# A change to a kernel

A Trainium2 kernel in Tile. Each change is traced through the code before it is run; then its result is given, and at the end why.

## The inputs

From the reference program:

~~~python
kernel_name = 'mk_decoder_preln_d4_seqx_r8_7ec63b'
~~~

The reference program's inputs, by name, type and shape:

~~~text
x: float32 [1, 1024, 128]
ctx_1024: float32 [1, 6404, 128]
mask_BxS2_bf1: bool [1, 6404]
mask_Bx1x1xS2_ik0: int32 [1, 1, 1, 6404]
L0_attn_W_Q: float32 [128, 128]
L0_attn_W_K: float32 [128, 128]
L0_attn_W_V: float32 [128, 128]
L0_attn_W_O: float32 [128, 128]
L0_xattn_Wq: float32 [128, 1024]
L0_xattn_bq: float32 [1024]
L0_xattn_Wk: float32 [128, 1024]
L0_xattn_bk: float32 [1024]
L0_xattn_Wv: float32 [128, 1024]
L0_xattn_bv: float32 [1024]
L0_xattn_Wo: float32 [1024, 128]
L0_xattn_bo: float32 [128]
L0_ffn_w1_w: float32 [512, 128]
L0_ffn_w1_s: float32 [512]
L0_ffn_w2_w: float32 [512, 128]
L0_ffn_w2_s: float32 [512]
L0_ffn_h1_w: float32 [512, 512]
L0_ffn_h1_s: float32 [512]
L0_ffn_h2_w: float32 [512, 512]
L0_ffn_h2_s: float32 [512]
L0_ffn_w3_w: float32 [128, 512]
L0_ffn_w3_s: float32 [128]
L1_attn_Wq: float32 [128, 1024]
L1_attn_bq: float32 [1024]
L1_attn_Wk: float32 [128, 1024]
L1_attn_bk: float32 [1024]
L1_attn_Wv: float32 [128, 1024]
L1_attn_bv: float32 [1024]
L1_attn_Wo: float32 [1024, 128]
L1_attn_bo: float32 [128]
L1_xattn_Wq: float32 [128, 128]
L1_xattn_Wkv: float32 [128, 256]
L1_ffn_W1: float32 [512, 128]
L1_ffn_b1: float32 [512]
L1_ffn_W2: float32 [128, 512]
L1_ffn_b2: float32 [128]
L2_attn_W_in: float32 [192, 128]
L2_attn_W_gate: float32 [192, 128]
L2_attn_conv_w: float32 [192, 1, 4]
L2_attn_conv_b: float32 [192]
L2_attn_W_out: float32 [128, 192]
L2_attn_rg_in_w: float32 [192, 192]
L2_attn_rg_in_b: float32 [192]
L2_attn_rg_gate_w: float32 [192, 192]
L2_attn_rg_gate_b: float32 [192]
L2_attn_forget_lambda: float32 [192]
L2_attn_mlp_gate_w: float32 [192, 128]
L2_attn_mlp_up_w: float32 [192, 128]
L2_attn_mlp_down_w: float32 [128, 192]
L2_attn_norm1_w: float32 [128]
L2_attn_norm2_w: float32 [128]
L2_xattn_Wq: float32 [128, 128]
L2_xattn_Wk: float32 [128, 128]
L2_xattn_Wv: float32 [128, 128]
L2_xattn_Wo: float32 [128, 128]
L2_ffn_sim_matrix: float32 [128, 16]
L2_ffn_gates: float32 [16]
L2_ffn_q_proj: float32 [16, 128, 128]
L2_ffn_k_proj: float32 [16, 128, 128]
L2_ffn_v_proj: float32 [16, 128, 128]
L2_ffn_o_proj: float32 [16, 128, 128]
L3_attn_W_Q: float32 [8, 16, 16]
L3_attn_W_K: float32 [8, 16, 16]
L3_attn_W_V: float32 [8, 16, 16]
L3_attn_W_G: float32 [128, 128]
L3_attn_W_O: float32 [128, 128]
L3_attn_gn_weight: float32 [128]
L3_attn_gn_bias: float32 [128]
L3_xattn_Wq: float32 [128, 128]
L3_xattn_bq: float32 [128]
L3_xattn_Wk: float32 [128, 128]
L3_xattn_bk: float32 [128]
L3_xattn_Wv: float32 [128, 128]
L3_xattn_bv: float32 [128]
L3_xattn_Wo: float32 [128, 128]
L3_xattn_bo: float32 [128]
L3_ffn_gate: float32 [128, 8]
L3_ffn_experts_w1: float32 [8, 128, 512]
L3_ffn_experts_w2: float32 [8, 512, 128]
L3_ffn_experts_w3: float32 [8, 128, 512]
~~~

## The kernel

This version passes the check below. Parts that the changes do not touch are left out, as marked.

~~~python
import math
from contextlib import ExitStack
import numpy as np
import concourse.bass as bass
import concourse.tile as tile
from concourse import mybir
from concourse.masks import make_identity, make_causal_mask
F32 = mybir.dt.float32
BF16 = mybir.dt.bfloat16
I32 = mybir.dt.int32
U8 = mybir.dt.uint8
AF = mybir.ActivationFunctionType
ALU = mybir.AluOpType
AX = mybir.AxisListType
PSUM = bass.MemoryType.PSUM
P = 128
S = 1024
NT = S // P
D = 128
NK = 6404
NKT = (NK + P - 1) // P
BANK = 512
# ... lines 23 to 144 left out
def _interleave(*gens):
    gens = list(gens)
    while gens:
        for it in list(gens):
            try:
                next(it)
            except StopIteration:
                gens.remove(it)
def _run(gen):
    for _ in gen:
        pass
class Decoder:
    def __init__(self, ctx, tc, I):
# ... lines 158 to 166 left out
        self.ident = b.tile([P, P], F32, name="ident")
        make_identity(nc, self.ident)
# ... lines 169 to 200 left out
    def matmul(self, *a, **k):
        return self.tc.keep_in_program_order(self.nc.tensor.matmul(*a, **k))
# ... lines 203 to 209 left out
        return ps.tile([P, BANK], F32, tag="m", name="m")
    def transposed(self, ps, dst, src, scale=None):
        nc = self.nc
        for h in range(2):
            m = self.m(ps)
            for i in range(4):
                nc.tensor.transpose(m[:, i * P:(i + 1) * P], src[:, 4 * h + i, :], self.ident)
            o = dst[:, h * BANK:(h + 1) * BANK]
            if scale is None:
# ... lines 219 to 236 left out
    def rmsnormed(self, out, src, tmp):
# ... lines 238 to 240 left out
        nc.vector.tensor_reduce(rs, tmp, AX.X, ALU.add)
# ... lines 242 to 247 left out
    def add_product(self, ps, pairs):
        nc = self.nc
        for h in range(2):
            m = self.m(ps)
            for i in range(4):
                t = 4 * h + i
                for n, (l, r) in enumerate(pairs):
# ... lines 255 to 258 left out
    def hidden(self, ps, w, src):
        for h in range(2):
            m = self.m(ps)
            for n, (a, b) in enumerate(zip(w, src)):
                self.nc.tensor.matmul(m[:a.shape[1], :], lhsT=a, rhs=b[:, h * BANK:(h + 1) * BANK],
                                      start=n == 0, stop=n == len(w) - 1)
            yield h, slice(h * BANK, (h + 1) * BANK), m
    def small_out(self, ps, pool, o, w):
        oT = pool.tile([P, S], F32, tag="ofT", name="ofT", bufs=1)
        self.transposed(ps, oT, o)
        self.add_product(ps, [(oT, w)])
    def rotated(self, ps, pool, out, w, ws, cos, sin, scale=None):
# ... lines 271 to 273 left out
        for o, wt, tab in ((a, w, cos), (b, ws, sin)):
            for _, hs, m in self.hidden(ps, [wt], [self.xT]):
                if scale is None:
# ... lines 277 to 279 left out
        for h in range(2):
            hs = slice(h * BANK, (h + 1) * BANK)
# ... lines 282 to 288 left out
    def wide_attention(self, ps, pool, qT, kT, v, nk, take, fill=iter(())):
        nc = self.nc
        nkt, nch = (nk + P - 1) // P, (nk + BANK - 1) // BANK
        mpad = pool.tile([P, 4, P], F32, tag="mpad", name="mpad", bufs=1)
        nc.gpsimd.memset(mpad, 0.0)
# ... lines 294 to 296 left out
        def maxima(h, neg):
            mx = pool.tile([P, 4, nch], F32, tag="mx", name="mx")
            for c in range(nch):
                a, b = c * BANK, min((c + 1) * BANK, nk)
                for t in range(4):
                    q0 = h * BANK + t * P
                    m = self.m(ps)
                    nc.tensor.matmul(m[:, :b - a], lhsT=qT[:, q0:q0 + P], rhs=kT[:, a:b], start=True, stop=True)
                    nc.vector.tensor_reduce(mx[:, t, c:c + 1], m[:, :b - a], AX.X, ALU.max)
                    yield
            r = pool.tile([P, 4], F32, tag="r", name="r")
            part = pool.tile([P, 4], BF16, tag="part", name="part")
            nc.vector.tensor_reduce(r, mx, AX.X, ALU.max, negate=True)
            for i in range(3):
                nc.vector.tensor_copy(part, r)
                nc.vector.tensor_copy(mpad[:, :, i], part)
                if i < 2:
                    nc.vector.tensor_tensor(r, r, part, ALU.subtract)
            m = self.m(ps)
            for t in range(4):
                nc.tensor.transpose(m[:, t * P:(t + 1) * P], mpad[:, t, :], self.ident)
            part3 = pool.tile([P, BANK], BF16, tag="neg3", name="neg3", bufs=1)
            nc.vector.tensor_copy(part3, m)
            m = self.m(ps)
            nc.tensor.matmul(m, lhsT=three, rhs=part3, start=True, stop=True)
            nc.scalar.copy(neg, m)
        negs = [pool.tile([P, BANK], F32, tag="neg", name="neg") for _ in range(2)]
        for _ in maxima(0, negs[0]):
            next(fill, None)
        _run(fill)
        for h in range(2):
            hs = slice(h * BANK, (h + 1) * BANK)
            beside = maxima(1, negs[1]) if h == 0 else iter(())
            acc = ps.tile([P, BANK], F32, tag="acc", name="acc")
            tot = pool.tile([P, BANK], F32, tag="tot", name="tot")
            late = []
            def values(t, n, p):
                nc.tensor.matmul(acc, lhsT=v[:n, t, :], rhs=p[:n, :], start=t == 0, stop=t == nkt - 1)
            for t in range(nkt):
                n = min(P, nk - t * P)
# ... lines 337 to 340 left out
                nc.scalar.activation(p[:n, :], p[:n, :], AF.Exp)
# ... lines 342 to 345 left out
                next(beside, None)
                late.append((t, n, p))
                if len(late) > 1:
                    values(*late.pop(0))
            values(*late.pop(0))
            _run(beside)
            oT = pool.tile([P, BANK], F32, tag="oT", name="oT")
            self.copy(oT, acc)
            d, m = self.m(ps), self.m(ps)
            for i in range(4):
                cs = slice(i * P, (i + 1) * P)
                nc.tensor.matmul(d[:, i:i + 1], lhsT=tot[:, cs], rhs=self.ones[:, 0:1], start=True, stop=True)
                nc.tensor.transpose(m[:, cs], oT[:, cs], self.ident)
# ... lines 359 to 362 left out
    def l0_attn(self):
# ... lines 364 to 371 left out
        with tc.tile_pool(name="a", bufs=2) as pool:
            v = pool.tile([P, NT, 16, 9], F32, tag="v", name="v", bufs=1)
            nc.gpsimd.memset(v[:, :, :, 8:9], 1.0)
            mpad = pool.tile([P, 2, 4, P], F32, tag="mpad", name="mpad", bufs=1)
            nc.gpsimd.memset(mpad, 0.0)
# ... lines 377 to 379 left out
            causal = pool.tile([P, 2, P], BF16, tag="causal", name="causal", bufs=1)
            nc.vector.tensor_copy(causal[:, 0, :], cmask[:, 0, :])
            nc.vector.tensor_copy(causal[:, 1, :], self.ident)
            kPs = [[pool.tile([P, S], BF16, tag=f"kP{i}{k}", name="kP", bufs=1) for k in range(2)] for i in range(4)]
            qPs = [[pool.tile([P, S], BF16, tag=f"qP{i}{k}", name="qP", bufs=1) for k in range(2)] for i in range(4)]
            with tc.tile_pool(name="a0", bufs=2) as pool0, tc.tile_pool(name="a0_ps", bufs=2, space=PSUM) as ps0:
                ps = _Psum(ps0, m=8)
                for d, i, src in ((qd, 6, self.eps[:, 2:3]), (qd, 7, self.eps[:, 2:3]), (kd, 6, self.eps[:, 2:3]),
                                  (kd, 7, self.cols[:, C_THREE:C_THREE + 1])):
                    f = pool0.tile([P, BANK], BF16, tag="bar", name="fill")
# ... lines 390 to 392 left out
                cos, sin = self.tables(pool0, "c_rope")
                self.layernorm(ps)
                for d, c, which, scale in ((kd, 256, self.KPART, None),
                                           (qd, 0, self.QPART, float(np.float32(1.0) / np.sqrt(np.float32(8.0))))):
                    r = pool0.tile([P, S], F32, tag="r", name="r")
                    self.rotated(ps, pool0, r, w[:, c:c + 128], w[:, c + 128:c + 256], cos, sin, scale)
                    for h in range(2):
                        hs = slice(h * BANK, (h + 1) * BANK)
                        self.split(pool0, r[:, hs], d, which, hs.start, hs.stop)
                for g in range(4):
                    self.pairs_read(kPs[g], kd, g, S)
                    self.pairs_read(qPs[g], qd, g, S)
                for t0 in range(0, NT, 4):
                    m = self.m(ps)
                    for i in range(4):
                        t = t0 + i
                        nc.tensor.matmul(m[:, i * P:(i + 1) * P], lhsT=self.xT[:, t * P:(t + 1) * P], rhs=wv, start=True, stop=True)
                    nc.scalar.copy(v[:, t0:t0 + 4, :, 0:8], m.rearrange("p (t h r) -> p t h r", h=16, r=8))
                rows, self.keep0 = self.key_mask(ps, kept, "mask0", U8)
                steps = self.keys_left_out(ps, pool, self.keep0, rows)
# ... lines 413 to 429 stand in the diff
                self.small_out(_Psum(ps0, m=8), pool2, o, wo)
    def key_mask(self, ps, pool, name, dt):
        nc = self.nc
        raw = pool.tile([NKT, self.I[name].shape[1]], I32, tag="raw", name="raw", bufs=1)
        nc.sync.dma_start(out=raw, in_=self.I[name])
        rows = pool.tile([NKT, P], F32, tag="rows", name="rows", bufs=1)
        nc.vector.tensor_scalar(rows, raw.bitcast(dt), 0.0, None, ALU.not_equal)
        m = self.m(ps)
        nc.tensor.transpose(m[:, :NKT], rows, self.ident[:NKT, :NKT])
        keep = pool.tile([P, NKT], F32, tag="keep", name="keep", bufs=1)
        nc.vector.tensor_copy(keep, m[:, :NKT])
        nc.vector.tensor_scalar(rows, rows, 0.0, NEG, ALU.is_equal, ALU.mult)
        return rows, keep
    def mask_row(self, out, rows, t0=0, n=NK):
        nc, full = self.nc, n // P
        if full:
# ... lines 446 to 448 left out
    def keys_left_out(self, ps, pool, keep, rows):
# ... lines 450 to 457 left out
        nc.vector.tensor_reduce(cnt[:, 0:1], keep, AX.X, ALU.add)
# ... lines 459 to 465 left out
        def steps(ps):
            for i, (a, b) in enumerate(cuts):
                nc.vector.tensor_tensor_reduce(self.ctxT[:, a:b], self.ctxT[:, a:b], kept[:, a:b], 1.0, 0.0, ALU.mult, ALU.add,
                                               part[:, i:i + 1])
                yield
            nc.vector.tensor_reduce(mean[:, 0:1], part, AX.X, ALU.add)
            nc.vector.tensor_scalar(mean[:, 0:1], mean[:, 0:1], cnt[:, 0:1], None, ALU.mult)
            nc.vector.tensor_scalar(mean[:, 1:2], mean[:, 0:1], -1.0, None, ALU.mult)
            yield
            for a, b in cuts:
                g = pool.tile([P, BANK], F32, tag="other", name="other", bufs=2)
                nc.scalar.activation(g[:, :b - a], kept[:, a:b], AF.Identity, bias=mean[:, 0:1], scale=mean[:, 1:2])
                nc.gpsimd.tensor_tensor(self.ctxT[:, a:b], self.ctxT[:, a:b], g[:, :b - a], ALU.add)
                yield
            for a, b in cuts:
                m = ps.tile([P, BANK], F32, tag="s", name="s")
                self.matmul(m[:, :b - a], lhsT=w[:, 1024:1152], rhs=self.ctxT[:, a:b], start=True, stop=True)
                nc.scalar.activation(kT[:, a:b], m[:, :b - a], AF.Identity, bias=w[:, 2056:2057])
                yield
        return steps
    def l0_xattn(self):
# ... lines 487 to 490 left out
        chunks = (NK + BANK - 1) // BANK
        with tc.tile_pool(name="b", bufs=2) as pool, ExitStack() as banks:
            first = ExitStack()
            ps = _Psum(first.enter_context(tc.tile_pool(name="b0_ps", bufs=2, space=PSUM)), m=2, m2=3)
# ... lines 495 to 502 left out
            mpad = pool.tile([P, 4, P], F32, tag="mpad", name="mpad", bufs=1)
            nc.gpsimd.memset(mpad, 0.0)
# ... lines 505 to 512 left out
            def keys_of(p):
                hs_ = slice(p * P, (p + 1) * P)
                qT = pool.tile([P, S], F32, tag="qT", name="qT")
                kT = other if p % 2 else self.kT0
                def steps():
                    for _, hs, m in self.hidden(ps, [wq[:, hs_]], [self.xT]):
                        nc.vector.tensor_scalar(qT[:, hs], m, bq[:, p:p + 1], 0.125, ALU.add, ALU.mult)
                    for c in range(chunks if p else 0):
                        a, b = c * BANK, min((c + 1) * BANK, NK)
                        m = self.m(ps)
                        nc.tensor.matmul(m[:, :b - a], lhsT=wk[:, hs_], rhs=self.ctxT[:, a:b], start=True, stop=True)
                        nc.scalar.activation(kT[:, a:b], m[:, :b - a], AF.Identity, bias=bk[:, p:p + 1])
                        yield
                return qT, kT, steps()
            def maxima(qT, kT, fill, hf, neg, every):
                mx = pool.tile([P, 4, 2, 13], F32, tag="mx", name="mx")
                if fill:
                    next(fill, None)
                for c in range(chunks):
                    if fill:
                        next(fill, None)
                    a, b = c * BANK, min((c + 1) * BANK, NK)
                    for t in range(4):
                        q0 = hf * BANK + t * P
                        m = ps.tile([P, 2, BANK], F32, tag="m2", name="m2")
                        for j in range(2):
                            r = slice(64 * j, 64 * j + 64)
                            nc.tensor.matmul(m[:, j, :b - a], lhsT=qT[r, q0:q0 + P], rhs=kT[r, a:b], start=True, stop=True)
                        tc.keep_in_program_order(nc.vector.tensor_reduce(mx[:, t, :, c:c + 1], m[:, :, :b - a], AX.X, ALU.max))
                        yield
                r = pool.tile([P, 4, 2], F32, tag="r", name="r", bufs=1)
                part = pool.tile([P, 4, 2], BF16, tag="part", name="part", bufs=1)
                nc.vector.tensor_reduce(r, mx, AX.X, ALU.max, negate=True)
                mp = mpad.rearrange("p t (j r) -> p t j r", r=64)
                for i in range(3):
                    nc.vector.tensor_copy(part, r)
                    nc.vector.tensor_copy(mp[:, :, :, i], part)
                    if i < 2:
                        nc.vector.tensor_tensor(r, r, part, ALU.subtract)
                m = self.m(ps)
                for t in range(4):
                    nc.tensor.transpose(m[:, t * P:(t + 1) * P], mpad[:, t, :], self.ident)
                nc.vector.tensor_copy(neg, m)
                m = ps.tile([P, 2, BANK], F32, tag="m2", name="m2")
                for j in range(2):
                    h = slice(64 * j, 64 * j + 64)
                    nc.tensor.matmul(m[:, j, :], lhsT=three[h, :], rhs=neg[h, :], start=True, stop=True)
                nc.scalar.copy(every, m)
            def fill_values(v, p, t0):
                ts = range(t0, min(t0 + 4, NKT))
                m = self.m(ps)
                for i, t in enumerate(ts):
# ... lines 565 to 572 left out
            def core(p, hf, qT, kT, neg, every, v, beside, before):
                hs = slice(hf * BANK, (hf + 1) * BANK)
                acc = ps.tile([P, BANK], F32, tag="acc", name="acc")
                tot = pool.tile([P, 2, BANK], F32, tag="tot", name="tot")
                late = []
                def values():
                    for t, n, pr in late:
# ... lines 580 to 582 left out
                    late.clear()
                if hf == 0 and p:
                    fill_values(v, p, 0)
                for t0 in range(0, NKT, 2):
                    new = []
                    for t in range(t0, min(t0 + 2, NKT)):
                        n = min(P, NK - t * P)
                        s = ps.tile([P, 2, BANK], F32, tag="s", name="s")
                        for j in range(2):
                            r = slice(64 * j, 64 * j + 64)
# ... lines 593 to 595 left out
                    for t, n, s in new:
                        pr = pool.tile([P, 2, BANK], F32, tag="p", name="p", bufs=4)
                        tc.keep_in_program_order(nc.vector.tensor_tensor(pr[:n], s[:n], every[:n], ALU.add))
                        nc.scalar.activation(pr[:n], pr[:n], AF.Exp, bias=drop[:n, t:t + 1], scale=keep[:n, t:t + 1])
                        ps_.append((t, n, pr))
                        if t == t0:
                            next(beside, None)
# ... lines 603 to 608 left out
                    late += ps_
                    if hf == 0 and p and t0 % 4 == 0 and t0 + 4 < NKT:
                        fill_values(v, p, t0 + 4)
                    if t0 + 2 < NKT:
                        next(beside, None)
# ... lines 614 to 616 left out
                oT = pool.tile([P, BANK], F32, tag="oT", name="oT", bufs=1)
                nc.vector.tensor_copy(oT, acc)
                def end():
# ... lines 620 to 626 left out
                    m2 = ps.tile([P, 2, BANK], F32, tag="m2", name="m2")
                    ms = [m2[:, 0, :], m2[:, 1, :]]
                    for t in range(4):
                        for j in range(2):
                            r = slice(64 * j, 64 * j + 64)
                            nc.tensor.matmul(ms[j][:, t * P:(t + 1) * P], lhsT=oT[r, t * P:(t + 1) * P],
# ... lines 633 to 638 left out
                _run(beside)
                return end
            def next_max(n, now):
                if n == 16:
                    return None, iter(())
                neg = pool.tile([P, BANK], BF16, tag="neg", name="neg")
                every = pool.tile([P, 2, BANK], F32, tag="every", name="every")
                qT, kT, fill = now[:2] + (None,) if n % 2 else keys_of(n // 2)
                return (qT, kT, neg, every), maxima(qT, kT, fill, n % 2, neg, every)
            cur, steps = next_max(0, None)
            v = pool.tile([P, NKT, P], F32, tag="v", name="v", bufs=1)
            for i, _ in enumerate(steps):
# ... lines 651 to 653 left out
            ps = _Psum(banks.enter_context(tc.tile_pool(name="b_ps", bufs=2, space=PSUM)), m=1, m2=1, s=2, acc=1)
            end = None
            for n in range(16):
                if n % 2 == 0 and n:
                    v = pool.tile([P, NKT, P], F32, tag="v", name="v", bufs=1)
                nxt, steps = next_max(n + 1, cur)
                end = core(n // 2, n % 2, *cur, v, steps, end)
# ... lines 661 to 665 left out
    def l0_ffn(self):
# ... lines 667 to 670 left out
        with tc.tile_pool(name="f", bufs=2) as pool, tc.tile_pool(name="f_ps", bufs=2, space=PSUM) as ps0:
# ... lines 672 to 674 left out
            for c in range(4):
                cs = slice(c * P, (c + 1) * P)
                a, b = self.hidden(ps, [w1[:, cs]], [self.xT]), self.hidden(ps, [w1[:, 512:1024][:, cs]], [self.xT])
                for (_, hs, ma), (_, _, mb) in zip(a, b):
# ... lines 679 to 682 left out
            for k, w in ((2, w2), (3, w3)):
                dst = pool.tile([P, 4, S], F32, tag="h", name="hn")
                for c in range(4):
                    for _, hs, m in self.hidden(ps, [w[:, i * 512 + c * P:i * 512 + (c + 1) * P] for i in range(4)],
# ... lines 687 to 701 left out
    def l1_attn(self):
# ... lines 703 to 707 left out
        with tc.tile_pool(name="c", bufs=2) as pool, tc.tile_pool(name="c_ps", bufs=2, space=PSUM) as ps0:
# ... lines 709 to 717 left out
            def all_values():
                for hf in range(2):
                    hs = slice(hf * BANK, (hf + 1) * BANK)
# ... lines 721 to 725 left out
            def projected(p):
                cs = slice(p * P, (p + 1) * P)
                qT = pool.tile([P, S], F32, tag="qT", name="qT")
                kT = pool.tile([P, S], F32, tag="kT", name="kT")
                for o, w, b in ((kT, wk, bk), (qT, wq, bq)):
                    for _, hs, m in self.hidden(ps, [w[:, cs]], [self.xT]):
                        nc.scalar.activation(o[:, hs], m, AF.Relu, bias=b[:, p:p + 1])
                k = pool.tile([P, NT, P], F32, tag="k", name="k")
                for hf in range(2):
                    m = self.m(ps)
                    for i in range(4):
                        t = 4 * hf + i
                        nc.tensor.transpose(m[:, i * P:(i + 1) * P], kT[:, t * P:(t + 1) * P], self.ident)
                    nc.scalar.copy(k[:, 4 * hf:4 * hf + 4, :].rearrange("p t d -> p (t d)"), m)
                qs = []
                for i, tb in enumerate(turn):
# ... lines 742 to 745 left out
            def summed(p, k):
                vt = pool.tile([P, NT, 2, 2, VW], F32, tag="vt", name="vt")
                for i, tb in enumerate(turn_tok):
# ... lines 749 to 771 left out
            def core(p, qT, kT, qs, st):
                o = pool.tile([P, NT, 2, 64], F32, tag="o", name="o")
                prs = []
                for t0 in range(0, NT, 4):
                    ss = [self.m(ps), self.m(ps)]
                    for i in range(4):
                        ts = slice((t0 + i) * P, (t0 + i + 1) * P)
                        for j, m in enumerate(ss):
                            r = slice(64 * j, 64 * j + 64)
# ... lines 781 to 787 left out
                for t0 in range(0, NT, 4):
                    ms = [self.m(ps), self.m(ps)]
                    for i in range(4):
                        t, at = t0 + i, slice(i * VW, (i + 1) * VW)
                        for j, m in enumerate(ms):
                            nc.tensor.matmul(m[:, at], lhsT=prs[t0 // 2 + j][:, i, :], rhs=v[:, t, 2 * p + j, :],
                                             start=True, stop=t == 0)
                        for c in range(2 if t else 0):
                            for j, m in enumerate(ms):
                                r = slice(64 * j, 64 * j + 64)
                                nc.tensor.matmul(m[:, at], lhsT=qs[c][r, t * P:(t + 1) * P],
                                                 rhs=st[r, t - 1, c * VW:(c + 1) * VW], start=False, stop=c == 1)
                    for j, m in enumerate(ms):
# ... lines 801 to 806 left out
            def onto(p, o):
                oT = pool.tile([P, S], F32, tag="oT", name="oT")
                for hf in range(2):
                    m = self.m(ps)
                    for i in range(4):
                        nc.tensor.transpose(m[:, i * P:(i + 1) * P], o[:, 4 * hf + i].rearrange("p j d -> p (j d)"), self.ident)
                    nc.scalar.copy(oT[:, hf * BANK:(hf + 1) * BANK], m)
                for t in range(NT):
                    nc.tensor.matmul(acc[:, t * P:(t + 1) * P], lhsT=oT[:, t * P:(t + 1) * P], rhs=w3[:, p * P:(p + 1) * P],
# ... lines 816 to 820 left out
            for p in range(8):
                nxt = projected(p + 1) if p < 7 else None
                if o is not None:
# ... lines 824 to 831 left out
    def l1_xattn(self):
        nc, tc = self.nc, self.tc
        w = self.weights("D1")
        with tc.tile_pool(name="d", bufs=2) as pool, tc.tile_pool(name="d_ps", bufs=2, space=PSUM) as ps0:
# ... lines 836 to 845 left out
            for _, hs, m in self.hidden(ps, [w[:, :128]], [self.xT]):
                nc.vector.tensor_scalar(qT[:, hs], m, 1.0 / math.sqrt(128.0), None, ALU.mult)
            def fill():
                for t0 in range(0, NKT, 4):
                    m = self.m(ps)
                    ts = range(t0, min(t0 + 4, NKT))
                    for i, t in enumerate(ts):
# ... lines 853 to 860 left out
                    yield
# ... lines 862 to 864 left out
    def l1_ffn(self):
        nc, tc = self.nc, self.tc
        w = self.weights("G1", "G_b2")
        with tc.tile_pool(name="g", bufs=2) as pool, tc.tile_pool(name="g_ps", bufs=2, space=PSUM) as ps0:
            ps = _Psum(ps0, m=8)
            wt = pool.tile([P, 2, 512], F32, tag="wt", name="wt", bufs=1)
            for i in range(2):
                src = w[:, 512 * i:512 * i + 512]
                tot = pool.tile([P, 1], F32, tag="tot", name="tot")
                nc.vector.tensor_reduce(tot, src, AX.X, ALU.add, apply_absolute_value=True)
# ... lines 875 to 889 left out
            for c in range(4):
                for _, hs, m in self.hidden(ps, [wt[:, 0, c * P:(c + 1) * P]], [self.xT]):
                    nc.scalar.activation(hid[:, c, hs], m, AF.Gelu, bias=w[:, 1024 + c:1025 + c])
            self.add_product(ps, [(hid[:, c, :], wt[:, 1, c * P:(c + 1) * P]) for c in range(4)])
    def l2_attn(self):
# ... lines 895 to 900 left out
        with tc.tile_pool(name="h", bufs=1) as pool, tc.tile_pool(name="h_ps", bufs=2, space=PSUM) as ps0:
# ... lines 902 to 906 left out
            def beside(n):
                for _ in range(n):
                    next(keys, None)
# ... lines 910 to 913 left out
            nc.scalar.activation(y, y, AF.Exp)
# ... lines 915 to 925 left out
            beside(2)
            self.normalised(self.xn, self.x)
            beside(2)
# ... lines 929 to 935 left out
            for c in range(2):
                cs = slice(96 * c, 96 * c + 96)
# ... lines 938 to 941 left out
            beside(1)
# ... lines 943 to 951 left out
            for c in range(2):
                for o, wt, bias in ((ig, wri, bi), (al, wrg, bg)):
                    for _, hs, m in self.hidden(ps, [wt[:, 192 * i + 96 * c:192 * i + 96 * c + 96] for i in range(2)],
                                                [u[:, i, :] for i in range(2)]):
                        nc.scalar.activation(o[:, c, hs], m[:96, :], AF.Sigmoid, bias=bias[:, c:c + 1])
            for c in range(2):
                nc.scalar.activation(al[:, c, :], al[:, c, :], AF.Exp, scale=sp[:, c:c + 1])
            beside(2)
# ... lines 960 to 968 left out
            beside(3)
# ... lines 970 to 984 left out
            for c in range(2):
                cs = slice(96 * c, 96 * c + 96)
                for _, hs, m in self.hidden(ps, [wmg[:, cs]], [self.xT]):
                    nc.scalar.activation(gate[:, c, hs], m[:96, :], AF.Gelu)
                for _, hs, m in self.hidden(ps, [wmu[:, cs]], [self.xT]):
# ... lines 990 to 992 left out
    def split(self, pool, src, dst, which, a, b):
# ... lines 994 to 1001 left out
        for i, k in enumerate(which):
            nc.sync.dma_start(out=dst[:, i, a:b], in_=p[k][:, :n])
    def split_keys(self, ps, pool, w, kd, bk=None, mask=None):
        nc = self.nc
        if mask is not None:
            rows, keep = self.key_mask(ps, pool, mask, I32)
            some = self.some
            nc.vector.tensor_reduce(some[:, 0:1], keep, AX.X, ALU.add)
# ... lines 1010 to 1018 left out
            yield
        for c in range((NK + BANK - 1) // BANK):
# ... lines 1021 to 1025 left out
            if bk is None:
# ... lines 1027 to 1030 left out
            yield
            if mask is not None:
# ... lines 1033 to 1040 left out
                yield
    def all_values(self, ps, v, w, copy):
        nc = self.nc
        for t0 in range(0, NKT, 4):
            m = self.m(ps)
            ts = range(t0, min(t0 + 4, NKT))
            for i, t in enumerate(ts):
                n = min(P, NK - t * P)
                nc.tensor.matmul(m[:n, i * P:(i + 1) * P], lhsT=self.ctxT[:, t * P:t * P + n], rhs=w, start=True, stop=True)
            full = sum((t + 1) * P <= NK for t in ts)
            for lo, cnt, n in ((0, full, P), (full, len(ts) - full, NK % P)):
                if cnt:
                    copy(v[:n, t0 + lo:t0 + lo + cnt, :, 0:8],
                         m[:n, lo * P:(lo + cnt) * P].rearrange("p (t h r) -> p t h r", h=16, r=8))
            yield
    def pairs_read(self, tiles, src, g, n):
        step = 4 * BANK
        for a in range(0, n, step):
            b = min(a + step, n)
# ... lines 1060 to 1086 stand in the diff
        nc.vector.tensor_reduce(r, mx, AX.X, ALU.max, negate=True)
        mp = mpad.rearrange("p a t (j r) -> p t a j r", r=64)
        for i in range(3):
            nc.vector.tensor_copy(part, r)
# ... lines 1091 to 1109 stand in the diff
        def values(t, n, off, ws):
            for j in range(4):
                matmul(acc[32 * j:32 * j + v.shape[3], off:], lhsT=v[:n, t, 4 * g + j, :], rhs=ws[j][:n, :BANK - off],
                       start=t == 0, stop=t == nkt - 1, tile_position=(0, 32 * j))
        for t in range(nkt):
            n = min(P, nk - t * P)
# ... lines 1116 to 1122 stand in the diff
                if wide:
                    both = ps.tile([P, 2, BANK], F32, tag="s", name="s")
                    p2 = pool.tile([P, 2, BANK], F32, tag="p", name="p", bufs=5)
                    ss, pp = [both[:, 0, :], both[:, 1, :]], [p2[:, 0, :], p2[:, 1, :]]
                else:
                    ss = [ps.tile([P, BANK], F32, tag="s", name="s") for _ in range(2)]
                    pp = [pool.tile([P, BANK], F32, tag="p", name="p", bufs=10) for _ in range(2)]
                for j in range(2):
                    r = slice(64 * j, 64 * j + rows)
                    matmul(ss[j][:n, :w], lhsT=kP[pair][r, t * P:t * P + n], rhs=qP[pair][r, hs], start=True, stop=not diag)
                if diag:
                    for j in range(2):
                        matmul(ss[j][:, :P], lhsT=causal[:, 0, :], rhs=causal[:, 1, :], start=False, stop=True)
                if wide:
                    nc.scalar.activation(p2[:n], both[:n], func)
                else:
# ... lines 1139 to 1156 stand in the diff
        m = ps.tile([P, 2, BANK], F32, tag="m2", name="m2")[:, 0, :] if "m2" in ps.bufs else self.m(ps)
        for i in range(4):
            nc.tensor.transpose(m[:, i * P:(i + 1) * P], oT[:, i * P:(i + 1) * P], self.ident)
        mv = m.rearrange("p (t j r) -> p t j r", t=4, r=32)
        rd = pool.tile([P, 4, 4], F32, tag="rd", name="rd")
        nc.vector.reciprocal(rd, mv[:, :, :, 8])
        ov = o[:, 4 * h:4 * h + 4, 32 * g:32 * g + 32].rearrange("p t (j r) -> p t j r", r=8)
        nc.vector.tensor_tensor(ov, mv[:, :, :, 0:8], rd[:, :, :, None].to_broadcast([P, 4, 4, 8]), ALU.mult)
    def l2_xattn(self):
        nc, tc = self.nc, self.tc
        w, kd = self.wx, self.kd2
        wx = self.w3
        nc.sync.dma_start(out=wx[:, 0:514], in_=self.I["X1"])
        for i, k in enumerate(("X_bv", "X_bo")):
            nc.sync.dma_start(out=wx[:, 514 + 128 * i:642 + 128 * i], in_=self.I[k].partition_broadcast(P))
        self.kd3 = self.dram.tile([P, 8, NK], BF16, name="kd3")
        qd = self.dram.tile([P, 6, S], BF16, name="qd2")
        with tc.tile_pool(name="e", bufs=2) as pool, tc.tile_pool(name="e_ps", bufs=2, space=PSUM) as ps0:
            ps = _Psum(ps0, m=1, s=3, acc=1)
            v = pool.tile([P, NKT, 16, 8], F32, tag="v", name="v", bufs=1)
            kPs = [[pool.tile([P, NK], BF16, tag=f"kP{i}{k}", name="kP", bufs=1) for k in range(2)] for i in range(2)]
            qPs = [[pool.tile([P, S], BF16, tag=f"qP{i}{k}", name="qP", bufs=1) for k in range(2)] for i in range(4)]
            def read(tiles, src, g, n):
                step = 4 * BANK
                for a in range(0, n, step):
                    b = min(a + step, n)
                    for i, t in enumerate(tiles):
# ... lines 1184 to 1187 left out
            read(kPs[0], kd, 0, NK)
            self.layernorm(ps)
            for _, hs, m in self.hidden(ps, [w[:, :128]], [self.xT]):
# ... lines 1191 to 1193 left out
            for g in range(4):
                read(qPs[g], qd, g, S)
            read(kPs[1], kd, 1, NK)
            vs = self.all_values(ps, v, w[:, 256:384], nc.vector.tensor_copy)
            next(vs)
            def between():
                for _ in vs:
                    yield
                    yield
                    yield
                for _ in self.split_keys(ps, pool, wx[:, 128:256], self.kd3, wx[:, 513:514], "mask3"):
                    yield
                    yield
            steps = between()
            for g in range(4):
                for h in range(2):
                    oT = pool.tile([P, BANK], F32, tag="oT", name="oT")
                    self.pairs_core(ps, pool, qPs[g], kPs[g % 2], v, g, h, oT, AF.Sigmoid, 48, between=steps)
                    m = self.m(ps)
                    for i in range(4):
                        nc.tensor.matmul(m[:, i * P:(i + 1) * P], lhsT=oT[:, i * P:(i + 1) * P],
# ... lines 1215 to 1217 left out
                if g < 2:
                    read(kPs[g], kd, g + 2, NK)
            _run(steps)
    def two_largest(self, pool, val, iota, e):
# ... lines 1222 to 1224 left out
        for k in range(2):
# ... lines 1226 to 1228 left out
            nc.vector.tensor_reduce(mxv, src, AX.X, ALU.max)
            nc.vector.tensor_tensor(hot, src, mxv.to_broadcast([P, NT, e]), ALU.is_equal)
            nc.vector.scalar_tensor_tensor(hot, hot, -32.0, iota, ALU.mult, ALU.add)
            nc.vector.tensor_reduce(fst, hot, AX.X, ALU.min)
# ... lines 1233 to 1245 left out
    def l2_ffn(self):
# ... lines 1247 to 1252 left out
        self.kP0 = [kp.tile([P, NK], BF16, tag=f"kP{k}", name="kP") for k in range(2)]
# ... lines 1254 to 1257 left out
        with tc.tile_pool(name="m", bufs=2) as pool:
# ... lines 1259 to 1267 left out
            nc.vector.tensor_copy(sel, self.ident[:E, 0:2, None].to_broadcast([E, 2, P]))
            def mixed(ps, outs, srcT, by_product=0):
                accs = [ps.tile([P, S], F32, tag=f"mix{i}", name=f"mix{i}") for i in range(len(outs))]
                for e in range(E):
                    aT = pool.tile([P, S], F32, tag="scT", name="scT", bufs=3)
                    if e < by_product:
                        for h in range(2):
                            hs = slice(h * BANK, (h + 1) * BANK)
# ... lines 1276 to 1282 left out
                    for acc, (_, w) in zip(accs, outs):
                        for h in range(2):
                            hs = slice(h * BANK, (h + 1) * BANK)
                            nc.tensor.matmul(acc[:, hs], lhsT=w[:, e * P:(e + 1) * P], rhs=aT[:, hs],
                                             start=e == 0, stop=e == E - 1)
                for acc, (dst, _) in zip(accs, outs):
                    for h in range(2):
                        hs = slice(h * BANK, (h + 1) * BANK)
                        self.copy(dst[:, hs], acc[:, hs])
            def token_major(ps, aT):
                for h in range(2):
                    m = self.m(ps)
                    for i in range(4):
                        t = 4 * h + i
                        nc.tensor.transpose(m[:, i * P:(i + 1) * P], aT[:, t * P:(t + 1) * P], self.ident)
                    yield slice(4 * h, 4 * h + 4), m.rearrange("p (t d) -> p t d", d=P)
            with tc.tile_pool(name="m_ps", bufs=2, space=PSUM) as ps0:
# ... lines 1300 to 1303 left out
                nc.vector.tensor_reduce(rs, tmp, AX.X, ALU.add)
# ... lines 1305 to 1329 left out
                (h0, _), (h1, _) = self.two_largest(pool, lg, self.iota(pool, E), E)
# ... lines 1331 to 1333 left out
                nc.vector.tensor_reduce(red, hard, AX.X, ALU.max)
# ... lines 1335 to 1339 left out
                nc.vector.tensor_reduce(red, lg, AX.X, ALU.max)
                nc.vector.tensor_tensor(lg, lg, red.to_broadcast([P, NT, E]), ALU.subtract)
                nc.scalar.activation(lg, lg, AF.Exp)
                nc.vector.tensor_tensor(lg, lg, hard, ALU.mult)
                nc.vector.tensor_reduce(red, lg, AX.X, ALU.add)
# ... lines 1345 to 1347 left out
                for h in range(2):
                    m = self.m(ps)
                    for i in range(4):
                        nc.tensor.transpose(m[:E, i * P:(i + 1) * P], wgt[:, 4 * h + i, :], self.ident)
# ... lines 1352 to 1360 left out
            with tc.tile_pool(name="m_ps2", bufs=2, space=PSUM) as ps0:
# ... lines 1362 to 1365 left out
            with tc.tile_pool(name="m_ps3", bufs=2, space=PSUM) as ps0:
# ... lines 1367 to 1372 left out
    def l3_attn(self):
# ... lines 1374 to 1379 left out
        with tc.tile_pool(name="r", bufs=2) as pool, tc.tile_pool(name="r_ps", bufs=2, space=PSUM) as ps0:
# ... lines 1381 to 1404 left out
            for h in range(2):
                m = self.m(ps)
                for i in range(4):
                    t = 4 * h + i
                    nc.tensor.transpose(m[:, i * P:(i + 1) * P], kT[:, t * P:(t + 1) * P], self.ident)
# ... lines 1410 to 1415 left out
            def scores(h):
                done = {}
                for b in range(2):
                    for pair in range(2):
                        s = ps.tile([P, 2, BANK], F32, tag="s", name="s")
                        for i in range(4):
                            ts = slice((4 * h + i) * P, (4 * h + i + 1) * P)
                            for j in range(2):
                                r = slice(64 * pair + 32 * j, 64 * pair + 32 * j + 32)
# ... lines 1425 to 1428 left out
                        done[b, pair] = p
# ... lines 1430 to 1439 left out
            def values(h, done):
                for b in range(2):
# ... lines 1442 to 1453 left out
                    oT = pool.tile([P, BANK], F32, tag="oT", name="oT")
                    nc.scalar.copy(oT, acc)
                    m = self.m(ps)
                    for i in range(4):
                        nc.tensor.transpose(m[:, i * P:(i + 1) * P], oT[:, i * P:(i + 1) * P], self.ident)
                    nc.vector.tensor_copy(y[:, 4 * h:4 * h + 4, :].rearrange("p t (s b r) -> p t s b r", s=4, b=2)[:, :, :, b, :],
                                          m.rearrange("p (t s r) -> p t s r", t=4, r=32)[:, :, :, 0:16])
            def out(h):
                hs = slice(4 * h, 4 * h + 4)
# ... lines 1463 to 1466 left out
                nc.vector.tensor_reduce(s, yv, AX.X, ALU.add)
# ... lines 1468 to 1470 left out
                nc.vector.tensor_reduce(s, sv, AX.X, ALU.add)
# ... lines 1472 to 1477 left out
                for i in range(4):
                    nc.tensor.transpose(m[:, i * P:(i + 1) * P], y[:, 4 * h + i, :], self.ident)
                cs = slice(h * BANK, (h + 1) * BANK)
# ... lines 1481 to 1492 left out
            for h in range(2):
                hs = slice(4 * h, 4 * h + 4)
# ... lines 1495 to 1500 left out
                    nc.gpsimd.tensor_tensor(gate[i][:, hs, :], gate[0][:, hs, :], b[:, None, :].to_broadcast([P, 4, D]), ALU.mult)
            values(1, done)
            out(0)
            out(1)
        self.l3_held.close()
    def l3_xattn(self):
        nc, tc = self.nc, self.tc
        w, some, kd = self.w3, self.some, self.kd3
        wo, bq = w[:, 384:512], w[:, 512:513]
        bv, bo = w[:, 514:642], w[:, 642:770]
        qd = self.dram.tile([P, 8, S], BF16, name="qd3")
        with tc.tile_pool(name="x", bufs=2) as pool:
            v = pool.tile([P, NKT, 16, 9], F32, tag="v", name="v", bufs=1)
            nc.gpsimd.memset(v[:, :, :, 8:9], 1.0)
            mpad = pool.tile([P, 2, 4, P], F32, tag="mpad", name="mpad", bufs=1)
            nc.gpsimd.memset(mpad, 0.0)
# ... lines 1517 to 1522 stand in the diff
                    f = pool0.tile([P, BANK], BF16, tag="bar", name="fill")
                    nc.vector.tensor_copy(f, src.to_broadcast([P, BANK]))
                    for h in range(2):
                        nc.sync.dma_start(out=qd[:, i, h * BANK:(h + 1) * BANK], in_=f)
                self.layernorm(ps)
                self.add_bias(bo)
                for _, hs, m in self.hidden(ps, [w[:, :128]], [self.xT]):
                    q = pool0.tile([P, BANK], F32, tag="k", name="q")
                    nc.vector.tensor_scalar(q, m, bq, some[:, 0:1], ALU.add, ALU.mult)
                    self.split(pool0, q, qd, self.QPART, hs.start, hs.stop)
                for g in range(4):
# ... lines 1534 to 1553 stand in the diff
            with tc.tile_pool(name="x3", bufs=2) as pool1, tc.tile_pool(name="x3_ps", bufs=2, space=PSUM) as ps0:
                ps = _Psum(ps0, m=1, s=3, acc=1)
                oT = pool1.tile([P, BANK], F32, tag="oT", name="oT")
                self.pairs_core(ps, pool1, qPs[3], kPs[1], v, 3, 1, oT, AF.Exp, 64)
                self.pairs_norm(ps, pool1, oT, o, 3, 1)
            with tc.tile_pool(name="x2", bufs=2) as pool2, tc.tile_pool(name="x2_ps", bufs=2, space=PSUM) as ps0:
                nc.vector.tensor_tensor(o, o, bv[:, None, :].to_broadcast([P, NT, D]), ALU.add)
                self.small_out(_Psum(ps0, m=8), pool2, o, wo)
        self.held.close()
    def l3_ffn(self):
        nc, tc = self.nc, self.tc
        E = 8
        gate = self.weights("Y_gate")[:, :E]
        with tc.tile_pool(name="y", bufs=2) as pool, tc.tile_pool(name="y_ps", bufs=2, space=PSUM) as ps0:
            ps = _Psum(ps0, m=8)
            self.layernorm(ps)
            m = self.m(ps)
# ... lines 1571 to 1578 left out
            nc.scalar.activation(ex, ex, AF.Exp)
# ... lines 1580 to 1585 left out
            for e in range(E):
# ... lines 1587 to 1589 left out
                for c in range(4):
                    cs = slice(c * P, (c + 1) * P)
                    a = self.hidden(ps, [w[:, cs]], [self.xT])
                    b = self.hidden(ps, [w[:, 512:1024][:, cs]], [self.xT])
                    for (_, hs, ma), (_, _, mb) in zip(a, b):
# ... lines 1595 to 1610 left out
    def tile(self, shape, dtype, tag, name):
        return self.pool.tile(shape, dtype, tag=tag, name=name, bufs=self.bufs[tag])
# ... lines 1613 to 1638 left out
~~~

## The check

Each version is built for the chip and then run in the instruction-level simulator with its race detector on. The run must end, and the outputs must be finite and agree with the reference within bounds. A version can fail by a data race, a semaphore race, a deadlock, NaN or inf, wrong values, a read of memory that it has not written, or a refusal by the build. The simulator fills memory that was never written with NaN and refuses most reads of bytes that still belong to an earlier tile. Tile gives a tile its slot at its first write; tiles of one tag take their slots in the order in which the code first writes them, while other ready work may be reordered; a deadlock over slots is found when the kernel is built.

## Change 1, to the kernel above

~~~diff
--- before.py
+++ after.py
@@ -413,17 +413,17 @@
             with tc.tile_pool(name="a1", bufs=2) as pool1, tc.tile_pool(name="a1_ps", bufs=2, space=PSUM) as ps0:
                 ps = _Psum(ps0, m2=2, s=3, acc=1)
                 steps = steps(ps)
-                def maxima(n):
-                    if n < 8:
-                        return self.pairs_max(ps, pool1, qPs[n % 4], kPs[n % 4], n // 4, mpad, S, causal)
-                    return ()
-                for step in maxima(0):
+                maxima = self.maxima_of(self.pairs_max(lambda: ps, pool1, qPs[n % 4], kPs[n % 4], n // 4, mpad, S, causal)
+                                        for n in range(8))
+                for _ in range(6):
+                    step = next(maxima)
                     step(0)
                     step(1)
                 for n in range(8):
                     g, h = n % 4, n // 4
                     oT = pool1.tile([P, BANK], F32, tag="oT", name="oT")
-                    self.pairs_core(ps, pool1, qPs[g], kPs[g], v, g, h, oT, AF.Exp, 64, maxima(n + 1), steps, causal)
+                    self.pairs_core(ps, pool1, qPs[g], kPs[g], v, g, h, oT, AF.Exp, 64,
+                                    (maxima, 4 if n < 2 else 6 if n == 2 else 8), steps, causal)
                     self.pairs_norm(ps, pool1, oT, o, g, h)
                 _run(steps)
             with tc.tile_pool(name="a2", bufs=2) as pool2, tc.tile_pool(name="a2_ps", bufs=2, space=PSUM) as ps0:
@@ -1060,27 +1060,28 @@
             for i, t in enumerate(tiles):
                 at = 16 * (2 * g + i)
                 self.nc.sync.dma_start(out=t[:, a:b], in_=src[at:at + 16, :, a:b].rearrange("p i c -> (p i) c"))
-    def pairs_max(self, ps, pool, qP, kP, h, mpad, nk=NK, causal=None):
+    def pairs_max(self, banks, pool, qP, kP, h, mpad, nk=NK, causal=None):
         nc = self.nc
         chunks = h + 1 if causal is not None else (nk + BANK - 1) // BANK
         mx = pool.tile([P, 4, 4, chunks], F32, tag="mx", name="mx")
-        for c in range(chunks):
-            for t in range(4):
-                q0 = h * BANK + t * P
-                a, b = c * BANK, min((c + 1) * BANK, nk if causal is None else q0 + P)
-                def step(pair, a=a, b=b, q0=q0, t=t, c=c):
-                    diag = causal is not None and b == q0 + P
-                    m = ps.tile([P, 2, BANK], F32, tag="m2", name="m2")
-                    for j in range(2):
-                        r = slice(64 * j, 64 * j + 64)
-                        self.matmul(m[:, j, :b - a], lhsT=qP[pair][r, q0:q0 + P], rhs=kP[pair][r, a:b], start=True, stop=not diag)
-                    if diag:
+        def steps():
+            for c in range(chunks):
+                for t in range(4):
+                    q0 = h * BANK + t * P
+                    a, b = c * BANK, min((c + 1) * BANK, nk if causal is None else q0 + P)
+                    def step(pair, a=a, b=b, q0=q0, t=t, c=c):
+                        diag = causal is not None and b == q0 + P
+                        m = banks().tile([P, 2, BANK], F32, tag="m2", name="m2")
                         for j in range(2):
-                            self.matmul(m[:, j, b - a - P:b - a], lhsT=causal[:, 1, :], rhs=causal[:, 0, :], start=False, stop=True)
-                    nc.vector.tensor_reduce(mx[:, t, 2 * pair:2 * pair + 2, c:c + 1], m[:, :, :b - a], AX.X, ALU.max)
-                yield step
-        self.pairs_neg(ps, pool, qP, h, mpad, mx)
-    def pairs_neg(self, ps, pool, qP, h, mpad, mx):
+                            r = slice(64 * j, 64 * j + 64)
+                            self.matmul(m[:, j, :b - a], lhsT=qP[pair][r, q0:q0 + P], rhs=kP[pair][r, a:b], start=True, stop=not diag)
+                        if diag:
+                            for j in range(2):
+                                self.matmul(m[:, j, b - a - P:b - a], lhsT=causal[:, 1, :], rhs=causal[:, 0, :], start=False, stop=True)
+                        nc.vector.tensor_reduce(mx[:, t, 2 * pair:2 * pair + 2, c:c + 1], m[:, :, :b - a], AX.X, ALU.max)
+                    yield step
+        return steps(), lambda: self.pairs_neg(banks, pool, qP, h, mpad, mx)
+    def pairs_neg(self, banks, pool, qP, h, mpad, mx):
         nc = self.nc
         r = pool.tile([P, 4, 4], F32, tag="r", name="r")
         part = pool.tile([P, 4, 4], BF16, tag="part", name="part")
@@ -1091,19 +1092,34 @@
             nc.vector.tensor_copy(mp[:, :, :, :, 7 + 8 * i], part.rearrange("p t (a j) -> p t a j", a=2))
             if i < 2:
                 nc.vector.tensor_tensor(r, r, part, ALU.subtract)
-        m = ps.tile([P, 2, BANK], F32, tag="m2", name="m2")
-        for pair in range(2):
-            for t in range(4):
-                nc.tensor.transpose(m[:, pair, t * P:(t + 1) * P], mpad[:, pair, t, :], self.ident)
-            q = qP[pair][:, h * BANK:(h + 1) * BANK]
-            nc.vector.tensor_tensor(q, q, m[:, pair, :], ALU.add)
+        def turned():
+            m = banks().tile([P, 2, BANK], F32, tag="m2", name="m2")
+            for pair in range(2):
+                for t in range(4):
+                    self.tc.keep_in_program_order(nc.tensor.transpose(m[:, pair, t * P:(t + 1) * P], mpad[:, pair, t, :], self.ident))
+                q = qP[pair][:, h * BANK:(h + 1) * BANK]
+                nc.vector.tensor_tensor(q, q, m[:, pair, :], ALU.add)
+        return turned
+    def maxima_of(self, units):
+        late = None
+        for steps, neg in units:
+            for i, step in enumerate(steps):
+                yield step
+                if i == 0 and late:
+                    late()
+                    late = None
+            late = neg()
+            if i == 0:
+                late = late()
+        if late:
+            late()
     def pairs_core(self, ps, pool, qP, kP, v, g, h, oT, func, rows, beside=None, between=None, causal=None):
         nc = self.nc
         acc = ps.tile([P, BANK], F32, tag="acc", name="acc")
         nc.vector.memset(acc, 0.0)
         wide = beside is None
         matmul = nc.tensor.matmul if wide else self.matmul
-        beside = iter(beside or ())
+        beside, count = beside or (iter(()), 0)
         late = []
         nk = NK if causal is None else (h + 1) * BANK
         nkt = (nk + P - 1) // P
@@ -1116,7 +1132,7 @@
             off = 0 if causal is None else max(t * P - h * BANK, 0)
             w, hs = BANK - off, slice(h * BANK + off, (h + 1) * BANK)
             diag = causal is not None and t >= 4 * h
-            step = next(beside, None)
+            mine = [next(beside, None) for _ in range(count * (t + 1) // nkt - count * t // nkt)]
             ws = []
             for pair in range(2):
                 both = None
@@ -1139,18 +1155,16 @@
                     for j in range(2):
                         nc.scalar.activation(pp[j][:n, :w], ss[j][:n, :w], func)
                 ws += pp
-                if step and pair == 0:
-                    step(0)
-                    step(1)
+                for step in mine[pair::2]:
+                    if step:
+                        step(0)
+                        step(1)
             if late:
                 values(*late.pop(0))
             late.append((t, n, off, ws))
             if between is not None:
                 next(between, None)
         values(*late.pop(0))
-        for step in beside:
-            step(0)
-            step(1)
         self.copy(oT, acc)
     def pairs_norm(self, ps, pool, oT, o, g, h):
         nc = self.nc
@@ -1517,6 +1531,7 @@
             o = pool.tile([P, NT, D], F32, tag="o", name="o", bufs=1)
             kPs = [self.kP0, [pool.tile([P, NK], BF16, tag=f"kP{k}", name="kP", bufs=1) for k in range(2)]]
             qPs = [[pool.tile([P, S], BF16, tag=f"qP{i}{k}", name="qP", bufs=1) for k in range(2)] for i in range(4)]
+            maxima = self.maxima_of(self.pairs_max(lambda: ps, pool, qPs[n // 2], kPs[n // 2 % 2], n % 2, mpad) for n in range(8))
             with tc.tile_pool(name="x0", bufs=2) as pool0, tc.tile_pool(name="x0_ps", bufs=2, space=PSUM) as ps0:
                 ps = _Psum(ps0, m=2, m2=3)
                 for i, src in ((6, some[:, 1:2]), (7, self.eps[:, 2:3])):
@@ -1534,20 +1549,17 @@
                     self.pairs_read(qPs[g], qd, g, S)
                 self.pairs_read(kPs[1], kd, 1, NK)
                 vs = self.all_values(ps, v, w[:, 256:384], nc.scalar.copy)
-                for step in self.pairs_max(ps, pool0, qPs[0], kPs[0], 0, mpad):
+                for _ in range(52 + 4):
+                    step = next(maxima)
                     step(0)
                     step(1)
                     next(vs, None)
             with tc.tile_pool(name="x1", bufs=2) as pool1, tc.tile_pool(name="x1_ps", bufs=2, space=PSUM) as ps0:
                 ps = _Psum(ps0, m2=2, s=3, acc=1)
-                def maxima(n):
-                    if n < 8:
-                        return self.pairs_max(ps, pool1, qPs[n // 2], kPs[n // 2 % 2], n % 2, mpad)
-                    return ()
                 for n in range(7):
                     g, h = n // 2, n % 2
                     oT = pool1.tile([P, BANK], F32, tag="oT", name="oT")
-                    self.pairs_core(ps, pool1, qPs[g], kPs[g % 2], v, g, h, oT, AF.Exp, 64, maxima(n + 1))
+                    self.pairs_core(ps, pool1, qPs[g], kPs[g % 2], v, g, h, oT, AF.Exp, 64, (maxima, 52))
                     if h == 1 and g < 2:
                         self.pairs_read(kPs[g], kd, g + 2, NK)
                     self.pairs_norm(ps, pool1, oT, o, g, h)
~~~

### Trace

1. Hunks in order.
- `l0_attn`: one stream `maxima` over 8 units; 6 steps before the loop; counts 4, 4, 6, 8, 8, 8, 8, 8. Touches tags `mx`, `r`, `part`, `m2`, `mpad`, `qPs`.
- `pairs_max`: returns `steps()` and a closure for `pairs_neg`; `mx` is allocated when the unit is drawn; PSUM comes through `banks()`.
- `pairs_neg`: the transposes of `mpad` and the add into `q` move into `turned`.
- `maxima_of`: new; runs `late()` after the next unit's first yield resumes.
- `pairs_core`: `mine` takes `count` steps spread over `nkt` trips; the closing drain of `beside` is removed.
- `l3_attn` is untouched; `l3_xattn`: the stream is built over `pool`, 56 steps ahead, 52 per core for n = 0..6.

2. Generator timing. With `next` calls numbered from 1 and a unit occupying calls s..e, `neg()` of that unit is traced during call e+1. Its `turned` is traced during call e+2, once the yield at `i == 0` of the next unit resumes. For the last unit, call e+1 runs `late = neg()` and then the closing `if late: late()`. `if i == 0: late = late()` needs a one-step unit; units have 4, 8 or 52 steps, so it never fires.

3. Is a step drawn but not yet traced when `neg()` reduces `mx`? `mine` is filled before its steps are called. If calls e and e+1 fall in one `mine`, `tensor_reduce(r, mx, ...)` is traced before step e writes `mx[:, 3, :, c]`. The groupings decide.

4. Layer 0 units. `chunks = h + 1` with `h = n // 4`: units 0..3 have 4 steps and units 4..7 have 8. Calls: U0 1-4, U1 5-8, U2 9-12, U3 13-16, U4 17-24, U5 25-32, U6 33-40, U7 41-48. The unit ends e are 4, 8, 12, 16, 24, 32, 40, 48.

5. Layer 0 groupings.
- Prologue: calls 1..6, each traced at once. `neg0` comes at call 5, `turned0` at call 6, ahead of core 0.
- Core 0: `nkt` = 4, count 4, one call per trip: 7, 8, 9, 10. `neg1` at 9 follows step 8, traced in the trip before. `turned1` at 10.
- Core 1: calls 11..14 singly; `neg2` at 13, `turned2` at 14.
- Core 2: count 6, `nkt` 4: `6*(t+1)//4` = 1, 3, 4, 6, so sizes 1, 2, 1, 2: [15], [16, 17], [18], [19, 20].

6. Core 2, trip t = 1. The list comprehension calls `next` twice. Call 16 yields U3's last step (c = 0, t = 3) without running it. Call 17 ends U3's loop and runs `late = neg()`, which traces `nc.vector.tensor_reduce(r, mx, AX.X, ALU.max, negate=True)` over the whole `[P, 4, 4, 1]` tile. At that point `mx[:, 0:3]` has been written by calls 13, 14 and 15. `mx[:, 3, 0:4, 0]` is written only by step 16, which is `mine[0]` and runs afterwards in `for step in mine[pair::2]` at `pair == 0`. The dependency tracker goes by trace order, so that later write is ordered after the reduce as a write after a read. The reduce therefore reads 16 bytes per partition that this tile has not written, on every schedule.

7. What do those bytes hold? `mx` comes from `pool1` with `bufs=2`. U0 and U1 take the two slots. U2 can be first written only after a release, and U0's tile is released first, after `neg0`. U3 then takes the slot left by U1. In a `[P, 4, 4, 1]` fp32 tile, `mx[:, 3]` is bytes 48..63, which U1's step at call 8 wrote in the same layout. The bytes are not fresh NaN fill; they still belong to an earlier `mx` tile, and the simulator refuses such a read. Whichever slot U3 lands in, an earlier unit of the same shape has written those bytes.

8. Rest of layer 0.
- Core 3: count 8, `nkt` 4, pairs [21,22], [23,24], [25,26], [27,28]. Step 24 is traced in trip 1, `neg4` at 25 and `turned4` at 26 in trip 2. No pair holds e and e+1.
- Cores 4..7: `nkt` 8, single calls 29-36, 37-44, 45-52, 53-60. `turned5` at 34, `turned6` at 42, `neg7` and `turned7` at 49, each one core ahead of its use.
- `turned3` at call 18 falls in core 2, ahead of core 3. Calls past 49 return `None`, and `if step:` skips them.

9. `mpad` has one buffer. `turned` of a unit (call e+2) is traced before the next `neg` (four or more calls later), so the transposes read the right unit's values. `turned4` adds into `qPs[0][:, 512:1024]` during core 3, which reads `qPs[3]`; core 0 read only columns 0..511 of `qPs[0]`.

10. Slots. `mx`: a unit's tile is released by `neg` at e+1, before the next unit's first write is traced, so two slots suffice. `m2` has 2 buffers; each tile is consumed by the `tensor_reduce` or `tensor_tensor` traced right after its matmuls, with no `s` or `acc` tile needed in between. `keep_in_program_order` on the transposes pins them in trace order, and everything they need is traced earlier, so these lines give no cycle. Banks are unchanged: 2×2 + 3 + 1 = 8.

11. Layer 3. `chunks` = 13, 52 steps per unit, ends at 52, 104, ..., 416. The prologue takes 56 single calls; `turned0` at 54 uses the `x0` pool through the late-bound `ps`. `all_values` has 13 trips, all drawn. `nkt` = 51 and count 52: `52*(t+1)//51` gives one call per trip and two at t = 50. Core n covers calls 57+52n .. 108+52n, so the pairs are [107,108], [159,160], and so on; none begins at a multiple of 52. Core 6 covers 369..420, so `neg7` and `turned7` run at call 417, before `x3`.

12. Layer 3 key reloads. `pairs_read(kPs[0], kd, 2, NK)` follows core 1, at call 160. U4 reads `kPs[0]` as group 2 from call 209, and U1's reads ended at call 104. `pairs_read(kPs[1], kd, 3, NK)` follows core 3, at call 264; U6 starts at 313 and U3 ended at 208. U2's early steps (105..108, in core 0) read `kPs[1]`, loaded in `x0`. Moving `mx`, `r` and `part` into `pool` costs about 2×832 bytes plus the small tiles for the pool's whole life; the total cannot be formed from the printed lines.

13. Weighing. Layer 3's schedule is consistent, and layer 0 is consistent except at core 2, trip 1, where calls 16 and 17 share one `mine`. There the reduce in `pairs_neg` reads `mx[:, 3]` of unit 3 before its writer, on every schedule, and the accesses are ordered, so no race is expected. The slot holds an earlier `mx` tile's bytes, so the forecast is a refused read rather than NaN. A space refusal from step 12 would come earlier, but nothing printed shows one.

Verdict before the run: it reads memory that it has not written, or goes out of bounds (chance of passing: 5 in 100).

### Result

The version read memory that it had not written, or went out of bounds.

~~~text
RuntimeError: Attempt to read data for sbuf tensor mx_714 (id: 114) accessed memory that's potentially conflicting with
  - mx_411 (line 1066, 
~~~

## Trying a fix

Steps 6 and 7 found this: `mx_714` fits unit 3's tile, and `mx_411`, allocated at line 1066, the earlier `mx` in its slot. The message is cut there. The repair must trace each drawn step before the next draw; drawing inside the pair loop covers every count.

~~~diff
--- before.py
+++ after.py
@@ -1133,5 +1133,5 @@
             w, hs = BANK - off, slice(h * BANK + off, (h + 1) * BANK)
             diag = causal is not None and t >= 4 * h
-            mine = [next(beside, None) for _ in range(count * (t + 1) // nkt - count * t // nkt)]
+            due = count * (t + 1) // nkt - count * t // nkt
             ws = []
             for pair in range(2):
@@ -1156,5 +1156,6 @@
                         nc.scalar.activation(pp[j][:n, :w], ss[j][:n, :w], func)
                 ws += pp
-                for step in mine[pair::2]:
+                for _ in range((due + 1 - pair) // 2):
+                    step = next(beside, None)
                     if step:
                         step(0)
~~~

Step 16 is now traced at pair 0 and call 17 is made at pair 1, so unit 3's reduce follows all its writers. Totals per trip stay the same, and every `turned` is still traced before its core. The negation and transposes move behind pair 0's scores, but depend only on earlier traced work, so no slot cycle is expected. Tiles and their sizes are unchanged. The remaining risk is a later fault that the refused read hid. Chance of passing: 90 in 100.

The patched version passed the check.

The passing run confirms that drawing each step inside the pair loop closes the refused read, and the check finds no later fault behind it; the patched version was not run on a chip. It cures the fault and keeps the streams and counts. "must trace each drawn step before the next draw" is too strong: [23, 24] was harmless, since a unit's steps have to be traced only before the call that follows its last one.

## Why change 1 failed

The rule comes from the code (all of a unit's steps must be traced before the `next` that follows its last one) and the check (most reads of bytes that still belong to an earlier tile are refused). Before the change, every `next` came after the previous step had run. By the code, a chip would subtract another group's maxima for 128 query rows; the shift largely cancels in `pairs_norm` unless `Exp` overflows or underflows (not run).

The trace in hindsight. Step 6 decided the case, and step 7 turned it into a refused read. Step 9's "four or more calls later" is off by one: counted from `turned` at e+2, the next `neg` after a four-step unit comes three calls later; the order it needs still holds. Step 10's "released by `neg` at e+1" is false for unit 3 in the failing version: step 16 writes that tile after `neg` is traced. Step 16 is still traced before unit 4's first write, so two slots still suffice; in the patched version step 10's wording holds. Step 7's "U3 then takes the slot left by U1" is a guess that the message does not confirm. Step 12's space doubt rested on left-out lines; the kernel built, which settles it, as it does step 10's cycle question. No second fault was named, and the patched version passed.

To carry over. When a generator yields closures and also traces instructions as it advances, check every place that calls `next` more than once before running what it got. List the call numbers per batch and look for a batch holding a unit's last step and the following call.
